# A change to a kernel

A Trainium2 kernel in raw Bass. Each change is traced through the code before it is run; then its result is given, and at the end why.

## The inputs

The reference program's inputs, by name, type and shape:

~~~text
x: float32 [4, 256, 128]
ctx_1024: float32 [4, 512, 128]
mask_1xSxS2_bk1: bool [1, 256, 512]
L0_xattn_Wq: float32 [128, 1024]
L0_xattn_bq: float32 [1024]
L0_xattn_Wk: float32 [128, 1024]
L0_xattn_bk: float32 [1024]
L0_xattn_Wv: float32 [128, 1024]
L0_xattn_bv: float32 [1024]
L0_xattn_Wo: float32 [1024, 128]
L0_xattn_bo: float32 [128]
L0_ffn_w_gate: float32 [128, 8]
L0_ffn_b_gate: float32 [8]
L0_ffn_W1: float32 [8, 128, 512]
L0_ffn_b1: float32 [8, 512]
L0_ffn_W2: float32 [8, 512, 128]
L0_ffn_b2: float32 [8, 128]
~~~

## The kernel

This version passes the check below. Parts that the changes do not touch are left out, as marked.

~~~python
from contextlib import ExitStack
import concourse.bass as bass
from concourse import mybir
from concourse.alu_op_type import AluOpType as ALU
ACT = mybir.ActivationFunctionType
AX = mybir.AxisListType
F32 = mybir.dt.float32
BF16 = mybir.dt.bfloat16
I32 = mybir.dt.int32
U8 = mybir.dt.uint8
P = 128
BANK = 512
TAIL = 64
MASKED = -1e30
HUGE = 3e38
EPS = 1e-5
def xattn_moe(nc, x, ctx_in, mask, Wq, bq, Wk, bk, Wv, bv, Wo, bo,
              w_gate, b_gate, W1, b1, W2, b2, out):
    B, S, D = x.shape
    SK = ctx_in.shape[1]
    HD = Wq.shape[1]
    DH = 64
    H = HD // DH
    E = w_gate.shape[1]
    F = W1.shape[2]
    QT = S // P
    NT = B * QT
    N = NT * P
    FT = HD // P
    HC = F // P
    SCALE = DH ** -0.5
# ... lines 32 to 37 stand in the diff
    with ExitStack() as stack:
        def sb(name, shape, dt=F32):
            return stack.enter_context(nc.sbuf_tensor(name, shape, dt))
        def sem(name):
            return stack.enter_context(nc.semaphore(name))
        banks = [stack.enter_context(nc.psum_tensor(f"bank{i}", [P, BANK], F32)) for i in range(8)]
        score_bank = [[banks[0], banks[1]], [banks[2], banks[3]]]
        turn_bank = [banks[4], banks[5]]
# ... lines 46 to 52 stand in the diff
        ctx_all = sb("ctx_all", [P, SK // P, D])
        wq_sb = sb("wq_sb", [P, HD])
        wk_sb = sb("wk_sb", [P, HD])
        wv_sb = sb("wv_sb", [P, HD])
# ... lines 57 to 61 left out
        bg_wide = sb("bg_wide", [P, 1, E])
# ... lines 63 to 65 left out
        ident = sb("ident", [P, P])
        ident_bf = sb("ident_bf", [P, P], BF16)
        ones = sb("ones", [P, P])
        ones_bf = sb("ones_bf", [P, P], BF16)
        before = sb("before", [P, P], BF16)
        minus_half = sb("minus_half", [P, NT])
        falling = sb("falling", [P, QT, E])
# ... lines 73 to 77 left out
        stats = sb("stats", [P, NT, nc.vector.BN_STATS_DIM])
        mean_var = sb("mean_var", [P, NT, nc.vector.BN_AGGR_DIM])
        var_eps = sb("var_eps", [P, NT])
        rstd = sb("rstd", [P, NT])
        normed = sb("normed", [P, NT, D])
# ... lines 83 to 92 left out
        ctx_T = sb("ctx_T", [P, BANK])
# ... lines 94 to 98 left out
        VO_BLOCKS = H * SK // P
        vo = sb("vo", [P, VO_BLOCKS, D])
# ... lines 101 to 105 left out
        stats2 = sb("stats2", [P, QT, nc.vector.BN_STATS_DIM])
        mean_var2 = sb("mean_var2", [P, QT, nc.vector.BN_AGGR_DIM])
        var_eps2 = sb("var_eps2", [P, QT])
        rstd2 = sb("rstd2", [P, QT])
        token_rows = sb("token_rows", [P, NT, ROW])
        normed2 = sb("normed2", [P, QT, D])
        normed2_T = sb("normed2_T", [P, S])
        logits = sb("logits", [P, QT, E])
        below_max = sb("below_max", [P, QT, E])
        exps = sb("exps", [P, QT, E])
        gate_neg_max = sb("gate_neg_max", [P, QT])
        gate_sum = sb("gate_sum", [P, QT])
        candidates = sb("candidates", [P, QT, E])
        chosen = sb("chosen", [P, QT])
        onehot = sb("onehot", [P, QT, E], BF16)
        seen = sb("seen", [P, E], BF16)
        ranks = sb("ranks", [P, QT, E])
        rank = sb("rank", [P, QT])
        row_of = sb("row_of", [P, NT], I32)
# ... lines 125 to 142 left out
        results = flat[:, TILES * (ROW + P + D):TILES * (ROW + P + 2 * D)].rearrange("p (t d) -> p t d", d=D)
        w1_stage = zero_padded[:, 0:3 * F].rearrange("p (i f) -> p i f", i=3)
        hidden = zero_padded[:, 3 * F:5 * F].rearrange("p (i f) -> p i f", i=2)
        b1_stage = sb("b1_stage", [P, 3, HC])
# ... lines 147 to 165 stand in the diff
        slot_ready, turned, turn_drained = sem("slot_ready"), sem("turned"), sem("turn_drained")
        staged, hid_filled, relu_done = sem("staged"), sem("hid_filled"), sem("relu_done")
        y_filled, plus_ready, result_ready, result_scattered = map(sem, ("y_filled", "plus_ready", "result_ready", "result_scattered"))
        tokens_ready = sem("tokens_ready")
        def semaphores(name):
            return {signal: sem(f"{name}_{signal}") for signal in (
                "ctx_loaded", "mask_ready", "filled", "drained", "odd_drained", "scored", "max_ready",
# ... lines 173 to 180 left out
        def steps(W):
            rotation = [work_bank, turn_bank[0], turn_bank[1]]
            turn = 0
            def rotating(stages):
                nonlocal turn
                for stage in stages:
                    yield "work", stage, rotation[turn % 3]
                    turn += 1
            keys = [("k", m) for m in range(0, FT, 1 if W == SK else 2)]
# ... lines 190 to 215 stand in the diff
                        if g == 0 and j == 1 and b >= 1:
                            yield "normalise", b - 1
                        if room:
                            yield "work", room.pop(0), work_bank
# ... lines 220 to 222 left out
                        if g == 0 and j == 1 and b >= 1:
                            yield "h_T", b - 1
                        if g == 0 and j == 0 and b >= 2:
                            yield "rank", b - 2
                        if room:
# ... lines 228 to 237 stand in the diff
                    yield "turn", held, 0
# ... lines 239 to 248 stand in the diff
                count += kind == "work"
                if kind == "work" and at == stage:
                    return count
# ... lines 252 to 258 stand in the diff
                             ctx_in.rearrange("(c r) k d -> r k c d", r=2)[r, SK - TAIL:SK, :, :]).then_inc(tail_loaded, 16)
            sp.dma_start(wk_sb[:], Wk).then_inc(wk_loaded, 16)
            sp.dma_start(wv_sb[:], Wv).then_inc(wv_loaded, 16)
            sp.dma_start(wo_sb[:], Wo.rearrange("(m p) d -> p m d", p=P)).then_inc(wo_loaded, 16)
            sp.dma_start(wg_sb[:], w_gate).then_inc(router_loaded, 16)
            sp.dma_start(bg_wide[:], b_gate.partition_broadcast(P).unsqueeze(1)).then_inc(router_loaded, 16)
            sp.wait_ge(more_consts, 2)
            sp.dma_start(regions[0:SPARE * P, :].rearrange("(t p) d -> p t d", p=P),
                         empty_row[:].to_broadcast([P, SPARE, ROW])).then_inc(regions_cleared, 16)
            sp.dma_start(regions[N:(E + 1) * N, :].rearrange("(t p) d -> p t d", p=P),
                         empty_row[:].to_broadcast([P, E * NT, ROW])).then_inc(regions_cleared, 16)
            sp.dma_start(w1_sb[:], W1.rearrange("e d f -> d e f")).then_inc(experts_loaded, 16)
            sp.dma_start(w2_sb[:].rearrange("p e (c d) -> p e c d", d=D),
                         W2.rearrange("e (c p) d -> p e c d", p=P)).then_inc(experts_loaded, 16)
            sp.dma_start(b2_wide[:], b2.partition_broadcast(P)).then_inc(experts_loaded, 16)
            sp.wait_ge(flag_ready, 1)
            flag = sp.value_load(short_flag[0:1, 0:1], min_val=0, max_val=1)
            with sp.If(flag == 0):
                for b in range(B):
                    if b:
                        sp.wait_ge(full["drained"], work_until(SK, ("ctx", b - 1)))
                    sp.dma_start(ctx_all[:], ctx_in[b].rearrange("(t p) d -> p t d", p=P)).then_inc(full["ctx_loaded"], 16)
            sp.wait_ge(table_ready, 1)
            sp.wait_ge(scattered, 16 * NT)
            for i in range(TILES):
                row = sp.value_load(first_row[0:1, i:i + 1], min_val=0, max_val=(E + 1) * N - P)
                sp.dma_start(tile_rows[:, i, :], regions[bass.ds(row, P), :]).then_inc(tile_loaded[i], 16)
        @block.gpsimd
        def _(pool):
            pool.memset(ident[:], 0.0).then_inc(cleared, 1)
            pool.memset(ones[:], 1.0).then_inc(consts_made, 1)
            pool.memset(minus_half[:], -0.5).then_inc(consts_made, 1)
            pool.wait_ge(cleared, 1)
# ... lines 292 to 302 stand in the diff
            pool.memset(empty_row[:, :, INDEX], float(N)).then_inc(more_consts, 1)
            pool.iota(falling[:], [[0, QT], [-1, E]], base=E, channel_multiplier=0,
                      allow_small_or_imprecise_dtypes=True).then_inc(more_consts, 1)
# ... lines 306 to 313 left out
            pool.memset(seen[:], 0.0).then_inc(more_consts, 1)
            pool.wait_ge(more_consts, 1)
            pool.affine_select(out=before[:], in_=ones_bf[:], compare_op=ALU.is_gt, fill=0.0, base=0,
# ... lines 317 to 334 stand in the diff
                HB = heads_a_bank(W)
                for j in range(QT):
                    hidden_keys = mask_u8[:, j, SK - W:SK].unsqueeze(1).to_broadcast([P, HB, W])
                    last = pool.tensor_scalar(mask_bias[:, j, :].rearrange("p (h w) -> p h w", w=W),
                                              hidden_keys, MASKED, None, ALU.mult)
                last.then_inc(signals["mask_ready"], 1)
                for kind, at, *rest in steps(W):
                    if kind == "inverse":
                        n, r = number(W, *at), rest[0]
                        pool.wait_ge(signals["inv_ready"], 2 * n + r + 1)
                        p = probs[:, n % 2, r, :].rearrange("p (h w) -> p h w", w=W)
                        inv = inv_sum[:, n % 2, r, 0:HB].unsqueeze(2).to_broadcast([P, HB, W])
                        pool.tensor_tensor(p, p, inv, ALU.mult).then_inc(signals["normalised"], 1)
# ... lines 348 to 351 left out
            pool.wait_ge(flag_ready, 1)
            flag = pool.value_load(short_flag[0:1, 0:1], min_val=0, max_val=1)
            with pool.If(flag == 1):
# ... lines 355 to 362 stand in the diff
                pool.wait_ge(tokens_ready, i + 1)
                pool.wait_ge(result_ready, i + 1)
                pool.indirect_dma_start(out=out_rows, out_offset=bass.IndirectOffsetOnAxis(ap=token_of[:, i:i + 1], axis=0),
# ... lines 366 to 382 left out
        def _(act):
            act.dma_start(bias_rows[0:FT, :], bq.rearrange("(m p) -> m p", p=P)).then_inc(biases_loaded, 16)
            act.dma_start(bias_rows[FT:2 * FT, :], bk.rearrange("(m p) -> m p", p=P)).then_inc(biases_loaded, 16)
            act.dma_start(bias_rows[2 * FT:3 * FT, :], bv.rearrange("(m p) -> m p", p=P)).then_inc(biases_loaded, 16)
            act.dma_start(bias_rows[3 * FT:NB, :], b1.rearrange("e (c p) -> (e c) p", p=P)).then_inc(biases_loaded, 16)
            act.dma_start(wq_sb[:], Wq).then_inc(wq_loaded, 16)
            act.dma_start(bo_wide[:], bo.partition_broadcast(P).unsqueeze(1)).then_inc(bo_loaded, 16)
# ... lines 390 to 398 stand in the diff
            def attention(W, signals):
                HB = heads_a_bank(W)
                width = SK if W == SK else B * W
                def exponentials(n, r):
                    act.wait_ge(signals["max_ready"], 2 * n + r + 1)
                    if n >= 2:
                        act.wait_ge(signals["turn_filled"], 2 * (n - 2) + r + 1)
# ... lines 406 to 410 left out
                    last.then_inc(signals["exp_done"], 1)
                def odd_heads(stage, bank, count):
                    act.wait_ge(signals["filled"], count)
# ... lines 414 to 422 left out
                    last.then_inc(signals["odd_drained"], 1)
                count = 0
# ... lines 425 to 433 left out
            act.wait_ge(flag_ready, 1)
            flag = act.value_load(short_flag[0:1, 0:1], min_val=0, max_val=1)
            with act.If(flag == 1):
# ... lines 437 to 443 stand in the diff
            def relu(i):
                act.wait_ge(hid_filled, i + 1)
                if i >= 2:
# ... lines 447 to 463 left out
        def _(pe):
            def queries(bank, b, m0):
                for m in range(m0, m0 + 2):
# ... lines 467 to 473 stand in the diff
                pe.wait_ge(normed_ready, i + 1)
# ... lines 475 to 514 stand in the diff
                count = turns = odd = 0
                free_when = {}
                count_at = {}
                def claim(bank, *reads):
                    for signal, value in free_when.get(id(bank), ()):
                        pe.wait_ge(signal, value)
                    free_when[id(bank)] = reads
                def work(stage, bank):
                    nonlocal count, odd
                    count += 1
                    count_at[stage] = count
                    kv = stage[0] in ("k", "v")
# ... lines 527 to 545 stand in the diff
                                             ctx_T[:, 0:width], start=True, stop=True)
                    elif stage[0] == "q":
                        last = queries(bank, *stage[1:])
                    else:
                        _, b, c = stage
                        if c == 0:
                            pe.wait_ge(signals["drained"], max(n for s, n in count_at.items() if s[0] == "v"))
                            pe.wait_ge(signals["odd_drained"], odd)
                            if b == 0:
                                pe.wait_ge(wo_loaded, 16)
                        for k in range(4):
                            blk = c * 4 + k
                            if W == SK:
                                h, t = blk // (SK // P), blk % (SK // P)
                                m, values = h // 2, kv_full[:, h // 2, h % 2, t * P:(t + 1) * P]
                            else:
                                m, values = blk, v_short[:, blk, b, :, :].rearrange("p r k -> p (r k)")
                            last = pe.matmul(bank[:, k * D:(k + 1) * D], values, wo_sb[:, m, :], start=True, stop=True)
                    last.then_inc(signals["filled"], 1)
                def score(b, j, g):
                    n = number(W, b, j, g)
                    if n == 0:
                        pe.wait_ge(consts_made, 4)
# ... lines 569 to 575 stand in the diff
                        bank = score_bank[n % 2][r]
                        if n >= 2:
                            pe.wait_ge(signals["exp_done"], 2 * (n - 2) + r + 1)
# ... lines 579 to 589 left out
                        last.then_inc(signals["scored"], 1)
# ... lines 591 to 599 left out
                def output(b, j, g):
                    if g == 0:
                        if b or j:
                            pe.wait_ge(x1_ready, b * QT + j)
                        if j == 0:
                            pe.wait_ge(signals["drained"], count_at["vo", b, 2 * groups(W) - 1])
                    base = 0 if W == SK else (b % 2) * 8
                    for r in range(2):
                        pe.wait_ge(signals["turn_drained"], turns - 1 + r)
# ... lines 609 to 613 left out
                    last.then_inc(signals["out_filled"], 1)
                for kind, at, *rest in steps(W):
                    if kind == "work":
                        work(at, rest[0])
                    elif kind == "score":
                        score(*at)
                    elif kind == "turn":
                        turn(*at, rest[0])
# ... lines 622 to 634 stand in the diff
            with pe.If(flag == 1):
# ... lines 636 to 649 stand in the diff
                pe.wait_ge(slot_ready, i + 1)
                pe.transpose(banks[4 + i % 2][:, 0:P], slot_normed[:, i, :], ident[:]).then_inc(turned, 1)
            def hidden_tile(i):
# ... lines 653 to 691 left out
        def _(dve):
            def chained(signal):
                links = 0
                def after(instruction):
                    nonlocal links
                    links += 1
                    instruction.then_inc(signal, 1)
                    dve.wait_ge(signal, links)
                return after
# ... lines 701 to 726 stand in the diff
                bias = bq_scaled[:, m:m + 2].unsqueeze(2).to_broadcast([P, 2, S])
# ... lines 728 to 789 stand in the diff
                count = 0
                after = chained(signals["dve_done"])
                def work(stage, bank):
                    nonlocal count
                    count += 1
                    dve.wait_ge(signals["filled"], count)
# ... lines 796 to 802 stand in the diff
                        bias = bias_T[0:DH, col:col + many].unsqueeze(2).to_broadcast([DH, many, width])
                        if W == SK:
                            to = kv_full[0:DH, stage[1]:stage[1] + 1, 0, :]
# ... lines 806 to 815 left out
                    elif stage[0] == "q":
                        last = drain_queries(bank, *stage[1:])
                    else:
                        _, b, c = stage
# ... lines 820 to 823 left out
                for kind, at, *rest in steps(W):
# ... lines 825 to 837 left out
                    elif kind == "turn":
                        turns += 1
                        dve.wait_ge(signals["turn_filled"], turns)
                        dve.tensor_copy(probs_T[:, rest[0], :], turn_bank[rest[0]][:]).then_inc(signals["turn_drained"], 1)
                    elif kind == "inverse":
                        n, r = number(W, *at), rest[0]
                        dve.wait_ge(signals["exp_done"], 2 * n + r + 1)
                        dve.reciprocal(inv_sum[:, n % 2, r, 0:HB], row_sum[:, n % 2, r, 0:HB]).then_inc(signals["inv_ready"], 1)
                    elif kind == "out":
                        b, j, g = at
                        if g == groups(W) - 1:
                            if b == 0 and j == 0:
                                dve.wait_ge(x_bo_ready, 1)
                            dve.wait_ge(signals["out_filled"], number(W, *at) + 1)
                            dve.scalar_tensor_tensor(out=token_rows[:, b * QT + j, 0:D], in0=out_bank[:, 0:D],
# ... lines 853 to 861 stand in the diff
                        drain_normed(at)
                    elif kind == "logits":
                        choose(at, after)
                    elif kind == "rank":
                        place(at, after)
            dve.wait_ge(flag_ready, 1)
            flag = dve.value_load(short_flag[0:1, 0:1], min_val=0, max_val=1)
            with dve.If(flag == 1):
# ... lines 870 to 883 stand in the diff
            after(dve.tensor_tensor(pairs[:], tiles_of[:].unsqueeze(1).to_broadcast([1, E, E]), upto[:], ALU.mult))
            after(dve.tensor_reduce(end_of[:], pairs[:], AX.X, ALU.add))
            after(dve.tensor_tensor(passed[:], tile_index[:], end_of[:].unsqueeze(1).to_broadcast([1, TILES, E]), ALU.is_ge))
# ... lines 887 to 892 left out
            dve.scalar_tensor_tensor(out=first_row[:], in0=first_f[:], scalar=-float(P), in1=row_f[:], op0=ALU.mult,
                                     op1=ALU.add).then_inc(table_ready, 1)
# ... lines 895 to 959 left out
~~~

## The check

Each version is built for the chip and then run in the instruction-level simulator with its race detector on. The run must end, and the outputs must be finite and agree with the reference within bounds. A version can fail by a data race, a semaphore race, a deadlock, NaN or inf, wrong values, a read of memory that it has not written, or a refusal by the build. The simulator fills memory that was never written with NaN and refuses most reads of bytes that still belong to an earlier tile. The race detector takes semaphore waits and drains, with what follows from them, as order. Queue order serves between TensorE's matmuls and transposes, except in the row-tile case below; on another engine it does not order a compute instruction's write after an earlier compute instruction's read, whatever the distance. It also counts as data races, when nothing orders them, two engines on one PSUM bank and 32-partition quadrant, reads included; two matmuls from different row tiles of one tiling mode into one bank and quadrant; and two Pool instructions in which different Q7 cores both read or both write the same 16 partitions, the cores being counted from each operand's start partition. A wait on an engine's compute instruction covers its earlier compute instructions. Most reads of SBUF or PSUM bytes last written under another tensor's name are refused, padding included.

## Change 1, to the kernel above

~~~diff
--- before.py
+++ after.py
@@ -32,6 +32,7 @@
     MEAN, RSTD, PROB, INDEX = D, D + 1, D + 2, D + 3
     ROW = D + 4
     TILES = NT + E - 1
+    ROUTED = [[QT * b + j for j in range(QT)] for b in range(B - 1)] + [[QT * (B - 1) + j] for j in range(QT)]
     SPARE = TILES - NT
     DVE_ZEROS = FT * SK * 5 // 8
     assert D == P and FT * 2 == H and QT == 2 and F == BANK and SPARE * P <= N
@@ -46,7 +47,8 @@
         work_bank = banks[6]
         out_bank = banks[7]
         x_bank = turn_bank
-        q0_bank = banks[0:4]
+        q0_bank = banks[0:3]
+        tail_bank = banks[3]
         x_tok = sb("x_tok", [P, B, QT, D])
         mask_u8 = sb("mask_u8", [P, QT, SK], U8)
         ctx_tail = sb("ctx_tail", [P, 2, D])
@@ -147,19 +149,23 @@
         token_of = sb("token_of", [P, TILES], I32)
         out_rows = out.rearrange("b s d -> (b s) d")
         regions = nc.dram_tensor("regions", [(E + 1) * N, ROW], F32).ap()
-        x_loaded, mask_loaded, tail_loaded, biases_loaded = map(sem, ("x_loaded", "mask_loaded", "tail_loaded", "biases_loaded"))
+        x_loaded = [sem("x_loaded0"), sem("x_loaded1")]
+        mask_loaded, tail_loaded, biases_loaded = map(sem, ("mask_loaded", "tail_loaded", "biases_loaded"))
         wq_loaded, wk_loaded, wv_loaded, wo_loaded, bo_loaded = map(sem, ("wq_loaded", "wk_loaded", "wv_loaded", "wo_loaded", "bo_loaded"))
         router_loaded, experts_loaded = sem("router_loaded"), sem("experts_loaded")
         cleared, consts_made, more_consts = sem("cleared"), sem("consts_made"), sem("more_consts")
         var_ready, rstd_ready, normed_ready, x_bo_ready = map(sem, ("var_ready", "rstd_ready", "normed_ready", "x_bo_ready"))
+        tail_filled, tail_drained = sem("tail_filled"), sem("tail_drained")
         bias_filled, bias_ready, flag_filled = sem("bias_filled"), sem("bias_ready"), sem("flag_filled")
         x_filled, x_drained, q0_filled, q0_drained = map(sem, ("x_filled", "x_drained", "q0_filled", "q0_drained"))
         far_min_ready, flag_ready, zeros_ready = sem("far_min_ready"), sem("flag_ready"), sem("zeros_ready")
         dve_done = sem("dve_done")
         x1_ready = sem("x1_ready")
         var2_ready, rstd2_ready, h_ready = sem("var2_ready"), sem("rstd2_ready"), sem("h_ready")
-        router_filled, router_drained = sem("router_filled"), sem("router_drained")
+        normed2_filled, normed2_drained, logits_filled, logits_drained, ranks_filled, ranks_drained = map(
+            sem, ("normed2_filled", "normed2_drained", "logits_filled", "logits_drained", "ranks_filled", "ranks_drained"))
         gate_max_ready, gate_sum_ready = sem("gate_max_ready"), sem("gate_sum_ready")
+        counts_filled = sem("counts_filled")
         onehot_ready, seen_ready, rows_ready, table_ready = map(sem, ("onehot_ready", "seen_ready", "rows_ready", "table_ready"))
         regions_cleared, scattered = sem("regions_cleared"), sem("scattered")
         tile_loaded = [sem(f"tile_loaded{i}") for i in range(TILES)]
@@ -190,26 +196,28 @@
             values = [("v", m) for m in range(0, FT, 1 if W == SK else 2)]
             held = None
             for b in range(B):
+                room = []
                 if W == SK:
-                    room = []
                     yield from rotating([("ctx", b)] + values + [("vo", b, c) for c in range(2 * groups(W))] + keys)
-                    if b:
-                        yield from rotating([("q", b, m) for m in range(0, FT, 2)])
+                    yield from rotating([("q", b, m) for m in range(0, FT, 2)][-1 if b == 0 else 0:])
+                elif b == 0:
+                    yield from rotating(keys + [("q", 0, FT - 2)])
                 else:
                     room = [("vo", b, 0), ("vo", b, 1)] + [("q", b + 1, m) for m in range(0, FT, 2) if b + 1 < B]
-                    if b == 0:
-                        yield from rotating([("ctx", 0)] + keys)
                 for j in range(QT):
                     for g in range(groups(W)):
                         now = (b, j, g)
                         yield "score", now
+                        if W != SK and b == 0 and j == 1:
+                            yield from rotating(values + [("vo", 0, 0), ("vo", 0, 1)])
                         yield "exp", now, 0
+                        yield "exp", now, 1
                         if W != SK and b == 0 and j == 0:
-                            yield from rotating(values[:2])
-                            yield "exp", now, 1
-                            yield from rotating(values[2:])
-                        else:
-                            yield "exp", now, 1
+                            yield from rotating([("q", 1, m) for m in range(0, FT, 2)])
+                            yield "inverse", now, 0
+                            yield "inverse", now, 1
+                            held = now
+                            continue
                         if held:
                             yield "turn", held, 0
                             yield "turn", held, 1
@@ -228,10 +236,15 @@
                             yield "work", room.pop(0), turn_bank[0]
                         if g == 0 and j == 0 and b >= 1 and W != SK:
                             yield "ln2", b - 1
+                        if g == 0 and j == 1 and b == B - 1:
+                            yield "ln2", b
+                            yield "logits", b - 1
+                            yield "normalise", b
+                            yield "h_T", b
                         yield "inverse", now, 1
                         if room:
                             yield "work", room.pop(0), turn_bank[1]
-                        if g == 0 and j == 1 and b >= 1:
+                        if g == 0 and j == 1 and 1 <= b < B - 1:
                             yield "logits", b - 1
                         held = now
                 if W == SK or b == B - 1:
@@ -239,10 +252,13 @@
                     yield "turn", held, 1
                     if b == B - 1:
                         yield "rank", b - 1
+                        yield "logits", b
                     yield "out", held
                     if b < B - 1:
                         yield "ln2", b
                     held = None
+            yield "rank", B - 1
+            yield "ln2", B
         def work_until(W, stage):
             count = 0
             for kind, at, *_ in steps(W):
@@ -252,7 +268,9 @@
         block = stack.enter_context(nc.Block())
         @block.sync
         def _(sp):
-            sp.dma_start(x_tok[:], x.rearrange("b (p j) d -> p b j d", j=QT)).then_inc(x_loaded, 16)
+            for i in range(2):
+                sp.dma_start(x_tok[:, 2 * i:2 * i + 2, :, :],
+                             x.rearrange("b (p j) d -> p b j d", j=QT)[:, 2 * i:2 * i + 2, :, :]).then_inc(x_loaded[i], 16)
             sp.dma_start(mask_u8[:], mask[0].rearrange("(p j) k -> p j k", j=QT)).then_inc(mask_loaded, 16)
             for r in range(2):
                 sp.dma_start(ctx_tail[r * TAIL:(r + 1) * TAIL, :, :],
@@ -292,11 +310,13 @@
             pool.affine_select(out=ident[:], in_=ident[:], compare_op=ALU.not_equal, fill=1.0, base=0,
                                pattern=[[-1, P]], channel_multiplier=1).then_inc(consts_made, 1)
             pool.memset(zero_padded[:, 0:FT * SK], 0.0).then_inc(zeros_ready, 1)
+            pool.wait_ge(consts_made, 3)
+            for i in range(2):
+                c = slice(i * NT // 2, (i + 1) * NT // 2)
+                pool.wait_ge(var_ready, i + 1)
+                pool.tensor_tensor(rstd[:, c], var_eps[:, c], minus_half[:, c], ALU.pow).then_inc(rstd_ready, 1)
+            pool.tensor_copy(ident_bf[:], ident[:]).then_inc(consts_made, 1)
             pool.memset(zero_padded[:, FT * SK + DVE_ZEROS:2 * FT * SK], 0.0).then_inc(zeros_ready, 1)
-            pool.wait_ge(consts_made, 3)
-            pool.wait_ge(var_ready, 1)
-            pool.tensor_tensor(rstd[:], var_eps[:], minus_half[:], ALU.pow).then_inc(rstd_ready, 1)
-            pool.tensor_copy(ident_bf[:], ident[:]).then_inc(consts_made, 1)
             pool.memset(empty_row[:], 0.0).then_inc(cleared, 1)
             pool.memset(ones_bf[:], 1.0).then_inc(more_consts, 1)
             pool.wait_ge(cleared, 2)
@@ -317,18 +337,20 @@
                                pattern=[[1, P]], channel_multiplier=-1).then_inc(more_consts, 1)
             pool.affine_select(out=upto[:], in_=ones[0:1, 0:E * E].rearrange("p (e k) -> p e k", k=E), compare_op=ALU.is_ge,
                                fill=0.0, base=0, pattern=[[1, E], [-1, E]], channel_multiplier=0).then_inc(more_consts, 1)
-            pool.wait_ge(x_loaded, 16)
+            pool.wait_ge(x_loaded[0], 16)
+            pool.wait_ge(x_loaded[1], 16)
             pool.wait_ge(bo_loaded, 16)
             pool.tensor_tensor(x_bo[:], x_tok[:].rearrange("p b j d -> p (b j) d"), bo_wide[:].to_broadcast([P, NT, D]),
                                ALU.add).then_inc(x_bo_ready, 1)
-            def second_deviation(b):
-                pool.wait_ge(var2_ready, b + 1)
-                pool.tensor_tensor(rstd2[:], var_eps2[:], minus_half[:, 0:QT], ALU.pow).then_inc(rstd2_ready, 1)
-            def scatter_rows(b):
-                if b == 0:
+            def second_deviation(k):
+                n = len(ROUTED[k])
+                pool.wait_ge(var2_ready, k + 1)
+                pool.tensor_tensor(rstd2[:, 0:n], var_eps2[:, 0:n], minus_half[:, 0:n], ALU.pow).then_inc(rstd2_ready, 1)
+            def scatter_rows(k):
+                if k == 0:
                     pool.wait_ge(regions_cleared, 32)
-                pool.wait_ge(rows_ready, b + 1)
-                for t in range(QT * b, QT * (b + 1)):
+                pool.wait_ge(rows_ready, k + 1)
+                for t in ROUTED[k]:
                     pool.indirect_dma_start(out=regions, out_offset=bass.IndirectOffsetOnAxis(ap=row_of[:, t:t + 1], axis=0),
                                             in_=token_rows[:, t, :], in_offset=None).then_inc(scattered, 16)
             def attention(W, signals):
@@ -355,8 +377,7 @@
                 attention(TAIL, short)
             with pool.Else():
                 attention(SK, full)
-            second_deviation(B - 1)
-            scatter_rows(B - 1)
+            scatter_rows(B)
             def scatter_result(i):
                 pool.wait_ge(tile_loaded[i], 16)
                 pool.tensor_copy(token_of[:, i:i + 1], tile_rows[:, i, INDEX:INDEX + 1]).then_inc(tokens_ready, 1)
@@ -390,9 +411,9 @@
             for i in range(2):
                 act.wait_ge(x_filled, i + 1)
                 act.activation(normed_T[:, i * BANK:(i + 1) * BANK], x_bank[i][:], ACT.Copy).then_inc(x_drained, 1)
-            def gate_sums(b):
-                act.wait_ge(gate_max_ready, b + 1)
-                for j in range(QT):
+            def gate_sums(k):
+                act.wait_ge(gate_max_ready, k + 1)
+                for j in range(len(ROUTED[k])):
                     last = act.activation(exps[:, j, :], logits[:, j, :], ACT.Exp, bias=gate_neg_max[:, j:j + 1],
                                           accum_out=gate_sum[:, j:j + 1])
                 last.then_inc(gate_sum_ready, 1)
@@ -437,7 +458,7 @@
                 attention(TAIL, short)
             with act.Else():
                 attention(SK, full)
-            gate_sums(B - 1)
+            gate_sums(B)
             def turned_rows(i):
                 act.wait_ge(turned, i + 1)
                 act.activation(rows_T[:, i * P:(i + 1) * P], banks[4 + i % 2][:, 0:P], ACT.Copy).then_inc(turn_drained, 1)
@@ -467,7 +488,12 @@
                     last = pe.matmul(bank[:, (m - m0) * S:(m - m0 + 1) * S], wq_sb[:, m * P:(m + 1) * P],
                                      normed_T[:, b * S:(b + 1) * S], start=True, stop=True)
                 return last
+            def warm_up(products):
+                for _ in range(products):
+                    last = pe.matmul(out_bank[:, 0:P], ones[:], ones[:], start=True, stop=True)
+                return last
             pe.wait_ge(consts_made, 3)
+            warm_up(8)
             pe.wait_ge(biases_loaded, 64)
             pe.transpose(work_bank[:, 0:NB], bias_rows[:], ident[0:NB, 0:NB]).then_inc(bias_filled, 1)
             for i in range(2):
@@ -475,40 +501,46 @@
                 for t in range(4):
                     last = pe.transpose(x_bank[i][:, t * P:(t + 1) * P], normed[:, i * 4 + t, :], ident[:])
                 last.then_inc(x_filled, 1)
+                if i == 0:
+                    pe.wait_ge(tail_loaded, 32)
+                    for t in range(2):
+                        last = pe.transpose(tail_bank[:, t * P:(t + 1) * P], ctx_tail[:, t, :], ident[:])
+                    last.then_inc(tail_filled, 1)
             pe.wait_ge(far_min_ready, 1)
             pe.matmul(out_bank[0:1, 0:1], far_min[:], ones[:, 0:1], start=True, stop=True).then_inc(flag_filled, 1)
             pe.wait_ge(wq_loaded, 16)
-            for i in range(FT // 2):
+            for i in range(FT // 2 - 1):
                 pe.wait_ge(x_drained, 1)
                 queries(q0_bank[i], 0, 2 * i).then_inc(q0_filled, 1)
             pe.wait_ge(x_drained, 2)
             pe.wait_ge(bias_ready, 1)
-            def transpose_rows(b):
-                pe.wait_ge(h_ready, b + 1)
-                for j in range(QT):
+            pe.wait_ge(tail_drained, 1)
+            def transpose_rows(k):
+                pe.wait_ge(h_ready, k + 1)
+                for j in range(len(ROUTED[k])):
                     last = pe.transpose(work_bank[:, j * P:(j + 1) * P], normed2[:, j, :], ident[:])
-                last.then_inc(router_filled, 1)
-            def gate_logits(b):
-                if b == 0:
+                last.then_inc(normed2_filled, 1)
+            def gate_logits(k):
+                if k == 0:
                     pe.wait_ge(router_loaded, 32)
-                pe.wait_ge(router_drained, 3 * b + 1)
-                for j in range(QT):
+                pe.wait_ge(normed2_drained, k + 1)
+                for j in range(len(ROUTED[k])):
                     last = pe.matmul(work_bank[:, j * E:(j + 1) * E], normed2_T[:, j * P:(j + 1) * P], wg_sb[:],
                                      start=True, stop=True)
-                last.then_inc(router_filled, 1)
-            def expert_ranks(b):
-                if b == 0:
+                last.then_inc(logits_filled, 1)
+            def expert_ranks(k):
+                if k == 0:
                     pe.wait_ge(more_consts, 10)
-                pe.wait_ge(onehot_ready, b + 1)
-                if b:
-                    pe.wait_ge(seen_ready, b)
-                for j in range(QT):
+                pe.wait_ge(onehot_ready, k + 1)
+                if k:
+                    pe.wait_ge(seen_ready, k)
+                for j in range(len(ROUTED[k])):
                     ranked = work_bank[:, j * E:(j + 1) * E]
                     pe.matmul(ranked, before[:], onehot[:, j, :], start=True, stop=False)
                     for i in range(j):
                         pe.matmul(ranked, ones_bf[:], onehot[:, i, :], start=False, stop=False)
                     last = pe.matmul(ranked, ones_bf[:], seen[:], start=False, stop=True)
-                last.then_inc(router_filled, 1)
+                last.then_inc(ranks_filled, 1)
             def attention(W, signals):
                 HB = heads_a_bank(W)
                 width = SK if W == SK else B * W
@@ -527,19 +559,15 @@
                     odd += kv
                     claim(bank, (signals["drained"], count), *([(signals["odd_drained"], odd)] if kv else []))
                     if stage[0] == "ctx":
-                        if W == SK:
-                            pe.wait_ge(signals["ctx_loaded"], 16 * (stage[1] + 1))
-                            for t in range(SK // P):
-                                last = pe.transpose(bank[:, t * P:(t + 1) * P], ctx_all[:, t, :], ident[:])
-                        else:
-                            pe.wait_ge(tail_loaded, 32)
-                            for t in range(2):
-                                last = pe.transpose(bank[:, t * P:(t + 1) * P], ctx_tail[:, t, :], ident[:])
+                        pe.wait_ge(signals["ctx_loaded"], 16 * (stage[1] + 1))
+                        for t in range(SK // P):
+                            last = pe.transpose(bank[:, t * P:(t + 1) * P], ctx_all[:, t, :], ident[:])
                     elif kv:
                         weights = wk_sb if stage[0] == "k" else wv_sb
                         if stage[1] == 0:
                             pe.wait_ge(wk_loaded if stage[0] == "k" else wv_loaded, 16)
-                            pe.wait_ge(signals["drained"], max(n for s, n in count_at.items() if s[0] == "ctx"))
+                            if W == SK:
+                                pe.wait_ge(signals["drained"], max(n for s, n in count_at.items() if s[0] == "ctx"))
                         for i in range(BANK // width):
                             m = stage[1] + i
                             last = pe.matmul(bank[:, i * width:(i + 1) * width], weights[:, m * P:(m + 1) * P],
@@ -569,7 +597,7 @@
                         pe.wait_ge(signals["mask_ready"], 1)
                     if g == 0 and j == 0:
                         if b == 0:
-                            pe.wait_ge(q0_drained, FT // 2)
+                            pe.wait_ge(q0_drained, FT // 2 - 1)
                         pe.wait_ge(signals["drained"], max(n for s, n in count_at.items() if s[0] == "k" or s[:2] == ("q", b)))
                         pe.wait_ge(signals["odd_drained"], odd)
                     for r in range(2):
@@ -622,13 +650,13 @@
                     elif kind == "out":
                         output(*at)
                     elif kind == "h_T":
-                        claim(work_bank, (router_drained, 3 * at + 1))
+                        claim(work_bank, (normed2_drained, at + 1))
                         transpose_rows(at)
                     elif kind == "logits":
-                        claim(work_bank, (router_drained, 3 * at + 2))
+                        claim(work_bank, (logits_drained, at + 1))
                         gate_logits(at)
                     elif kind == "rank":
-                        claim(work_bank, (router_drained, 3 * at + 3))
+                        claim(work_bank, (ranks_drained, at + 1))
                         expert_ranks(at)
             pe.wait_ge(flag_ready, 1)
             flag = pe.value_load(short_flag[0:1, 0:1], min_val=0, max_val=1)
@@ -636,14 +664,15 @@
                 attention(TAIL, short)
             with pe.Else():
                 attention(SK, full)
-            pe.wait_ge(router_drained, 3 * (B - 1))
-            transpose_rows(B - 1)
-            gate_logits(B - 1)
-            pe.wait_ge(router_drained, 3 * (B - 1) + 2)
-            expert_ranks(B - 1)
-            pe.wait_ge(router_drained, 3 * B)
-            pe.wait_ge(seen_ready, B)
-            pe.matmul(work_bank[0:1, 0:E], ones_bf[:, 0:1], seen[:], start=True, stop=True).then_inc(router_filled, 1)
+            warm_up(8)
+            pe.wait_ge(ranks_drained, B)
+            transpose_rows(B)
+            gate_logits(B)
+            pe.wait_ge(logits_drained, B + 1)
+            expert_ranks(B)
+            pe.wait_ge(ranks_drained, B + 1)
+            pe.wait_ge(seen_ready, B + 1)
+            pe.matmul(work_bank[0:1, 0:E], ones_bf[:, 0:1], seen[:], start=True, stop=True).then_inc(counts_filled, 1)
             def turn_rows(i):
                 if i >= 2:
                     pe.wait_ge(turn_drained, i - 1)
@@ -701,26 +730,33 @@
             after = chained(dve_done)
             dve.memset(zero_padded[:, FT * SK:FT * SK + DVE_ZEROS], 0.0).then_inc(zeros_ready, 1)
             x_flat = x_tok[:].rearrange("p b j d -> p (b j) d")
-            dve.wait_ge(x_loaded, 16)
-            for t in range(NT):
-                last = dve.bn_stats(stats[:, t, :], x_flat[:, t, :])
-            after(last)
-            for t in range(NT):
-                last = dve.bn_aggr(mean_var[:, t, :], stats[:, t, :])
-            after(last)
-            dve.tensor_scalar(var_eps[:], mean_var[:, :, 1], EPS, None, ALU.add).then_inc(var_ready, 1)
+            for i in range(2):
+                tiles = range(i * NT // 2, (i + 1) * NT // 2)
+                dve.wait_ge(x_loaded[i], 16)
+                for t in tiles:
+                    last = dve.bn_stats(stats[:, t, :], x_flat[:, t, :])
+                after(last)
+                for t in tiles:
+                    last = dve.bn_aggr(mean_var[:, t, :], stats[:, t, :])
+                after(last)
+                c = slice(tiles[0], tiles[-1] + 1)
+                dve.tensor_scalar(var_eps[:, c], mean_var[:, c, 1], EPS, None, ALU.add).then_inc(var_ready, 1)
+            def normalise_half(i):
+                dve.wait_ge(rstd_ready, i + 1)
+                for t in range(i * NT // 2, (i + 1) * NT // 2):
+                    last = dve.tensor_scalar(normed[:, t, :], x_flat[:, t, :], mean_var[:, t, 0:1], rstd[:, t:t + 1],
+                                             ALU.subtract, ALU.mult)
+                last.then_inc(normed_ready, 1)
+            normalise_half(0)
             dve.wait_ge(mask_loaded, 16)
             dve.tensor_reduce(far_min[:], mask_u8[:, :, 0:SK - TAIL], AX.XY, ALU.min).then_inc(far_min_ready, 1)
             dve.wait_ge(bias_filled, 1)
             dve.tensor_copy(bias_T[:], work_bank[:, 0:NB]).then_inc(bias_ready, 1)
-            dve.wait_ge(rstd_ready, 1)
-            for t in range(NT):
-                last = dve.tensor_scalar(normed[:, t, :], x_flat[:, t, :], mean_var[:, t, 0:1], rstd[:, t:t + 1],
-                                         ALU.subtract, ALU.mult)
-                if t % 4 == 3:
-                    last.then_inc(normed_ready, 1)
+            normalise_half(1)
             dve.wait_ge(bias_ready, 1)
             dve.tensor_scalar(bq_scaled[:], bias_T[:, 0:FT], SCALE, None, ALU.mult).then_inc(bias_ready, 1)
+            dve.wait_ge(tail_filled, 1)
+            dve.tensor_copy(ctx_T[:, 0:B * TAIL], tail_bank[:, 0:B * TAIL]).then_inc(tail_drained, 1)
             dve.wait_ge(flag_filled, 1)
             dve.tensor_scalar(short_flag[:], out_bank[0:1, 0:1], float(P), None, ALU.is_equal).then_inc(flag_ready, 1)
             def drain_queries(bank, b, m):
@@ -728,62 +764,66 @@
                 return dve.scalar_tensor_tensor(out=q_T[:, b % 2, m:m + 2, :], in0=bank[:].rearrange("p (m s) -> p m s", s=S),
                                                 scalar=SCALE, in1=bias, op0=ALU.mult, op1=ALU.add)
             dve.wait_ge(bias_ready, 2)
-            for i in range(FT // 2):
+            for i in range(FT // 2 - 1):
                 dve.wait_ge(q0_filled, i + 1)
                 drain_queries(q0_bank[i], 0, 2 * i).then_inc(q0_drained, 1)
-            def second_statistics(b):
-                for j in range(QT):
-                    dve.wait_ge(x1_ready, QT * b + j + 1)
-                    last = dve.bn_stats(stats2[:, j, :], token_rows[:, QT * b + j, 0:D])
-                return last
-            def second_aggregate():
-                for j in range(QT):
+            def second_statistics(k, after):
+                for j, t in enumerate(ROUTED[k]):
+                    dve.wait_ge(x1_ready, t + 1)
+                    last = dve.bn_stats(stats2[:, j, :], token_rows[:, t, 0:D])
+                after(last)
+                for j in range(len(ROUTED[k])):
                     last = dve.bn_aggr(mean_var2[:, j, :], stats2[:, j, :])
-                return last
-            def second_variance():
-                dve.tensor_scalar(var_eps2[:], mean_var2[:, :, 1], EPS, None, ALU.add).then_inc(var2_ready, 1)
-            def second_normalise(b):
-                dve.wait_ge(rstd2_ready, b + 1)
-                if b:
-                    dve.wait_ge(router_filled, 3 * (b - 1) + 1)
-                for j in range(QT):
-                    last = dve.tensor_scalar(normed2[:, j, :], token_rows[:, QT * b + j, 0:D], mean_var2[:, j, 0:1],
+                after(last)
+                n = len(ROUTED[k])
+                dve.tensor_scalar(var_eps2[:, 0:n], mean_var2[:, 0:n, 1], EPS, None, ALU.add).then_inc(var2_ready, 1)
+            def second_normalise(k):
+                dve.wait_ge(rstd2_ready, k + 1)
+                if k:
+                    dve.wait_ge(normed2_filled, k)
+                for j, t in enumerate(ROUTED[k]):
+                    last = dve.tensor_scalar(normed2[:, j, :], token_rows[:, t, 0:D], mean_var2[:, j, 0:1],
                                              rstd2[:, j:j + 1], ALU.subtract, ALU.mult)
                 last.then_inc(h_ready, 1)
-                dve.tensor_copy(token_rows[:, QT * b:QT * (b + 1), MEAN], mean_var2[:, :, 0])
-                dve.tensor_copy(token_rows[:, QT * b:QT * (b + 1), RSTD], rstd2[:])
-            def drain_normed(b):
-                dve.wait_ge(router_filled, 3 * b + 1)
-                dve.tensor_copy(normed2_T[:], work_bank[:, 0:S]).then_inc(router_drained, 1)
-            def wide(column):
-                return column.unsqueeze(2).to_broadcast([P, QT, E])
-            def choose(b, after):
-                if b == 0:
+                t, n = ROUTED[k][0], len(ROUTED[k])
+                dve.tensor_copy(token_rows[:, t:t + n, MEAN], mean_var2[:, 0:n, 0])
+                dve.tensor_copy(token_rows[:, t:t + n, RSTD], rstd2[:, 0:n])
+            def drain_normed(k):
+                n = len(ROUTED[k])
+                dve.wait_ge(normed2_filled, k + 1)
+                dve.tensor_copy(normed2_T[:, 0:n * P], work_bank[:, 0:n * P]).then_inc(normed2_drained, 1)
+            def wide(column, n):
+                return column[:, 0:n].unsqueeze(2).to_broadcast([P, n, E])
+            def choose(k, after):
+                n = len(ROUTED[k])
+                if k == 0:
                     dve.wait_ge(more_consts, 10)
                     dve.wait_ge(router_loaded, 32)
-                dve.wait_ge(router_filled, 3 * b + 2)
-                dve.tensor_tensor(logits[:], work_bank[:, 0:QT * E].rearrange("p (j e) -> p j e", e=E),
-                                  bg_wide[:].to_broadcast([P, QT, E]), ALU.add).then_inc(router_drained, 1)
-                dve.wait_ge(router_drained, 3 * b + 2)
-                dve.tensor_reduce(gate_neg_max[:], logits[:], AX.X, ALU.max, negate=True).then_inc(gate_max_ready, 1)
-                dve.wait_ge(gate_max_ready, b + 1)
-                after(dve.tensor_tensor(below_max[:], logits[:], wide(gate_neg_max[:]), ALU.add))
-                after(dve.scalar_tensor_tensor(out=candidates[:], in0=below_max[:], scalar=0.0, in1=falling[:],
-                                               op0=ALU.is_equal, op1=ALU.mult))
-                after(dve.tensor_reduce(chosen[:], candidates[:], AX.X, ALU.max))
-                dve.tensor_tensor(onehot[:], falling[:], wide(chosen[:]), ALU.is_equal).then_inc(onehot_ready, 1)
-                dve.wait_ge(gate_sum_ready, b + 1)
-                after(dve.reciprocal(token_rows[:, QT * b:QT * (b + 1), PROB], gate_sum[:]))
-            def place(b, after):
-                dve.wait_ge(router_filled, 3 * b + 3)
-                dve.tensor_tensor(ranks[:], work_bank[:, 0:QT * E].rearrange("p (j e) -> p j e", e=E), onehot[:],
-                                  ALU.mult).then_inc(router_drained, 1)
-                dve.wait_ge(router_drained, 3 * b + 3)
-                after(dve.tensor_reduce(rank[:], ranks[:], AX.X, ALU.add))
-                dve.scalar_tensor_tensor(out=row_of[:, QT * b:QT * (b + 1)], in0=chosen[:], scalar=float(N), in1=rank[:],
+                dve.wait_ge(logits_filled, k + 1)
+                dve.tensor_tensor(logits[:, 0:n, :], work_bank[:, 0:n * E].rearrange("p (j e) -> p j e", e=E),
+                                  bg_wide[:].to_broadcast([P, n, E]), ALU.add).then_inc(logits_drained, 1)
+                dve.wait_ge(logits_drained, k + 1)
+                dve.tensor_reduce(gate_neg_max[:, 0:n], logits[:, 0:n, :], AX.X, ALU.max, negate=True).then_inc(gate_max_ready, 1)
+                dve.wait_ge(gate_max_ready, k + 1)
+                after(dve.tensor_tensor(below_max[:, 0:n, :], logits[:, 0:n, :], wide(gate_neg_max, n), ALU.add))
+                after(dve.scalar_tensor_tensor(out=candidates[:, 0:n, :], in0=below_max[:, 0:n, :], scalar=0.0,
+                                               in1=falling[:, 0:n, :], op0=ALU.is_equal, op1=ALU.mult))
+                after(dve.tensor_reduce(chosen[:, 0:n], candidates[:, 0:n, :], AX.X, ALU.max))
+                dve.tensor_tensor(onehot[:, 0:n, :], falling[:, 0:n, :], wide(chosen, n), ALU.is_equal).then_inc(onehot_ready, 1)
+            def place(k, after):
+                t, n = ROUTED[k][0], len(ROUTED[k])
+                dve.wait_ge(gate_sum_ready, k + 1)
+                after(dve.reciprocal(token_rows[:, t:t + n, PROB], gate_sum[:, 0:n]))
+                dve.wait_ge(ranks_filled, k + 1)
+                dve.tensor_tensor(ranks[:, 0:n, :], work_bank[:, 0:n * E].rearrange("p (j e) -> p j e", e=E),
+                                  onehot[:, 0:n, :], ALU.mult).then_inc(ranks_drained, 1)
+                dve.wait_ge(ranks_drained, k + 1)
+                after(dve.tensor_reduce(rank[:, 0:n], ranks[:, 0:n, :], AX.X, ALU.add))
+                dve.scalar_tensor_tensor(out=row_of[:, t:t + n], in0=chosen[:, 0:n], scalar=float(N), in1=rank[:, 0:n],
                                          op0=ALU.mult, op1=ALU.add).then_inc(rows_ready, 1)
-                after(dve.tensor_tensor(seen[:], seen[:], onehot[:, 0, :], ALU.add))
-                dve.tensor_tensor(seen[:], seen[:], onehot[:, 1, :], ALU.add).then_inc(seen_ready, 1)
+                for j in range(n - 1):
+                    after(dve.tensor_tensor(seen[:], seen[:], onehot[:, j, :], ALU.add))
+                dve.tensor_tensor(seen[:], seen[:], onehot[:, n - 1, :], ALU.add).then_inc(seen_ready, 1)
             def attention(W, signals):
                 HB = heads_a_bank(W)
                 width = SK if W == SK else B * W
@@ -796,7 +836,7 @@
                     if stage[0] == "ctx":
                         last = dve.tensor_copy(ctx_T[:, 0:width], bank[:, 0:width])
                     elif stage[0] in ("k", "v"):
-                        if count == 2:
+                        if stage[1] == 0:
                             dve.wait_ge(zeros_ready, 3)
                         many = BANK // width
                         col = (FT if stage[0] == "k" else 2 * FT) + stage[1]
@@ -853,9 +893,7 @@
                                                      scalar=dead_row[:, j:j + 1], in1=x_bo[:, b * QT + j, :],
                                                      op0=ALU.add, op1=ALU.add).then_inc(x1_ready, 1)
                     elif kind == "ln2":
-                        after(second_statistics(at))
-                        after(second_aggregate())
-                        second_variance()
+                        second_statistics(at, after)
                     elif kind == "normalise":
                         second_normalise(at)
                     elif kind == "h_T":
@@ -870,14 +908,11 @@
                 attention(TAIL, short)
             with dve.Else():
                 attention(SK, full)
-            after(second_statistics(B - 1))
-            after(second_aggregate())
-            second_variance()
-            second_normalise(B - 1)
-            drain_normed(B - 1)
-            choose(B - 1, after)
-            place(B - 1, after)
-            dve.wait_ge(router_filled, 3 * B + 1)
+            second_normalise(B)
+            drain_normed(B)
+            choose(B, after)
+            place(B, after)
+            dve.wait_ge(counts_filled, 1)
             after(dve.tensor_copy(counts[:], work_bank[0:1, 0:E]))
             after(dve.tensor_tensor(pairs[:], counts[:].unsqueeze(2).to_broadcast([1, E, E]), thresholds[:], ALU.is_gt))
             after(dve.tensor_reduce(tiles_of[:], pairs[:], AX.X, ALU.add))
~~~

### Trace

**Step 1. The hunks in order.**
- `ROUTED` is new. With B = 4 (the x load is cut into two pairs of batches) and QT = 2 it is [[0,1],[2,3],[4,5],[6],[7]], five routing chunks.
- `q0_bank` shrinks to banks 0 to 2, and bank 3 becomes `tail_bank`.
- Semaphores: `x_loaded` becomes a pair. `tail_filled`/`tail_drained` are added. The router pair splits into one pair per stage, plus `counts_filled`.
- `steps`: the short path loses its "ctx" stage, q(0, 6) moves into the steps, and q(1), values and vo(0) move. Late "ln2", "normalise", "h_T", "logits" and "rank" entries are added.
- SP: two x loads. Pool: rstd in halves, and sized second deviation and scatters.
- ACT: `gate_sums(k)` is sized, with a tail call for B.
- PE: `warm_up(8)` twice into `out_bank[:, 0:P]`, tail transposes, and new router signals.
- DVE: halved statistics, the tail copy, sized router code, the reciprocal moved to `place`, and a changed `zeros_ready` test.

**Step 2. x and rstd halves.** DVE waits `x_loaded[i]` and computes statistics for tiles 0–3, then 4–7, incrementing `var_ready` each time. Pool waits 1 and 2 and writes `rstd[:, 0:4]`, then `rstd[:, 4:8]`. `normalise_half(i)` waits `rstd_ready` i+1. Pool needs `minus_half`, covered by `pool.wait_ge(consts_made, 3)`: the fourth increment (`ident_bf`) is issued only after that wait, so 3 means ones, minus_half and ident. Does a cycle form? PE does the bias transposes before the x transposes, and DVE reaches `bias_filled` after half 0, which needs nothing from PE. The order closes.

**Step 3. Tail context.** PE waits `tail_loaded` 32 and transposes two 128-column blocks into bank 3. DVE waits `tail_filled` 1 and copies 256 columns to `ctx_T`. Bank 3 is later `score_bank[1][1]`, and `ctx_T` is read by the k stages. PE passes `pe.wait_ge(tail_drained, 1)` before attention, so both uses come after the copy. On the full path DVE rewrites `ctx_T` only after a `filled` that PE issues later than that wait.

**Step 4. First queries.** FT = 8, so three products go to banks 0–2, and `q0_drained` is waited at 3 in score (0,0,0). The fourth, ("q",0,6), comes from `steps`. On the full path the slice `[-1:]` gives just that one. The score test `s[:2] == ("q", b)` includes it in the `drained` wait. No gap here.

**Step 5. Short path, batch 0.** Keys 0, 2, 4, 6 and q(0,6) take work, turn0, turn1, work, turn0. At j = 0: score, both exps, q(1,·), both inverses, `continue`. At j = 1: score, values, vo(0,0), vo(0,1), exps, then turns of the held step. vo with c = 0 waits for the largest v count, and all four v are already in `count_at`. q(1) writes `q_T[:, 1]`, which had no earlier reader. DVE now waits `zeros_ready` 3 when `stage[1] == 0`, which covers k(0) as the first work. ACT's corresponding lines (414–422) are left out, so whether they test a count cannot be told.

**Step 6. Router chunks: buffers reused.** Trip k = 3 sits at b = 3, j = 1: normalise 2, h_T 2, then ln2 3, logits 2, normalise 3, h_T 3.
- Does ln2 3 overwrite `mean_var2` under the first of normalise 2's two trailing copies, the MEAN copy that reads it? `after(last)` on the later bn_stats waits on a newer DVE instruction, which covers both.
- Does normalise 3 overwrite `normed2` early? It waits `normed2_filled` 3, from the chunk 2 transposes.
- Does the chunk 3 drain overwrite `normed2_T` under the gate matmul of chunk 2? `choose(2)` already waited `logits_filled` 3.

At the end, rank 2 precedes logits 3, and rank 3 precedes `choose(B)`. So `chosen`, `onehot` and `gate_sum` are consumed before they are rewritten. The moved reciprocal waits `gate_sum_ready` k+1 and comes before `rows_ready`, so the scatters read a finished PROB. Scatter count: 2+2+2+1+1 = 8 = NT, matching SP's wait.

**Step 7. First warm_up.** It reads `ones` after `consts_made` 3 and writes bank 7. The flag matmul that follows is another full-row TensorE write, for which queue order serves. No other engine has touched bank 7 by then. Operands are fp32 in SBUF with a PSUM output of 128 columns, which is legal.

**Step 8. Second warm_up.** After attention PE runs

`warm_up(8)`
`pe.wait_ge(ranks_drained, B)`

with `warm_up` writing `out_bank[:, 0:P]`. The question is who last reads bank 7. DVE does, at "out" for (3,1): it waits `out_filled`, then runs `scalar_tensor_tensor(... in0=out_bank[:, 0:D] ...).then_inc(x1_ready, 1)`, which brings `x1_ready` to 8.

The last steps are: turn, turn, rank 2, logits 3, out (3,1), rank 3, ln2 4. PE's waits from that out onward:
- `output(3,1,g)`: at most `x1_ready` 7, the read of the previous output. Its printed `turn_drained` waits concern the probability copies.
- rank 3: `claim(work_bank, ...)` waits what the preceding claim of that bank stored, (logits_drained, 4). `expert_ranks(3)` waits `onehot_ready` 4 and `seen_ready` 3.
- ln2: PE has no branch for it.

Does any of these follow DVE's read? `logits_drained` 4 and `onehot_ready` 4 come from `choose(3)`, which DVE runs at "logits", before "out". `seen_ready` 3 comes from `place(2)`, earlier still. None covers the DVE instruction that raises `x1_ready` to 8.

**Step 9. Could a later wait rescue it?** `ranks_drained` 4 comes from `place(3)`, which DVE runs after the out drain, and so it would cover the read. But it stands after the eight matmuls. The value-load branches are per engine and carry no printed barrier. The full path ends with the same step order, with (3,1,7) as the draining group, so both branches are exposed. The Trainium skill's PSUM page says that engines touching one bank and quadrant at once collide and the hardware does not arbitrate. Here the bytes overlap as well: columns 0–127 on all partitions.

**Step 10. Remaining places.** `transpose_rows(B)` follows `ranks_drained` 4. `gate_logits(4)` waits `normed2_drained` 5, and `expert_ranks(4)` waits `logits_drained` 5. The count matmul waits `ranks_drained` 5 and `seen_ready` 5, and DVE waits `counts_filled` 1. Every wait found has an increment that does not depend on it, so no deadlock shows.

**Step 11. Weighing.** The ordering gap on bank 7 exists on every schedule, because it is a missing wait and not a matter of timing: PE's warm-up writes against DVE's read of the last attention output. The unseen ACT zero wait is only a possible second race. The forecast is a data race report on `out_bank` near the end of attention. Damaged x1 values for the last token tile would be the consequence if it were not reported.

Verdict before the run: it fails with a data race (chance of passing: 5 in 100).

### Result

The version failed with a data race.

~~~text
PsumBankConflict: PSUM bank conflict (core 0): PE WRITE(bank7) and the earlier DVE READ(bank7) both use PSUM bank 7, partitions 0-31, and nothing orders them: the earlier instruction is DVE instruction #202 and engine PE is only synchronized with DVE instructions through #201.
Prior Instruction I-6345 : DVE TensorScalarPtr wait:S[short_out_filled]>=8 out=[dt.float32@token_rows_set+924:[[1056, 128], [1, 128]]] in=[dt.float32@bank7_set:[[512, 128], [1, 128]], dt.float32@dead_row_set+1:[[2, 128], [1, 1]], dt.float32@x_bo_set+896:[[1024, 128], [1, 128]]] op0=AluOpType.add reverse0=False op1=AluOpType.add reverse1=False apply_transpose=False is_tensor_scalar_addr=False is_scalar_tensor_tensor=True is_tensor_tensor_scan=False negate_second_output=False  update:S[x1_ready]++1
Current Instruction I-4824 :  PE Matmult out=[dt.float32@bank7_set:[[512, 128], [1, 128]]] in=[dt.float32@ones_set:[[128, 128], [1, 128]], dt.float32@ones_set:[[128, 128], [1, 128]]] start_tensor_calc=True stop_tensor_calc=True tile_size=(128, 128) tile_position=(0, 0) 
~~~

## Trying a fix

Step 8 found this fault. The message's DVE instruction #202 is the last attention drain, reading bank 7 and incrementing `x1_ready`; the PE Matmult is the second `warm_up(8)`, synchronized only through #201. PE needs `x1_ready` at NT, i.e. 8, before those products; waiting there keeps them ahead of `ranks_drained`.

~~~diff
--- before.py
+++ after.py
@@ -665,4 +665,5 @@
             with pe.Else():
                 attention(SK, full)
+            pe.wait_ge(x1_ready, NT)
             warm_up(8)
             pe.wait_ge(ranks_drained, B)
~~~

Each of the NT = 8 attention outputs raises `x1_ready` once, so the wait covers the last DVE read of bank 7 on both branches. That drain needs only `out_filled`, which PE has already signalled, so no deadlock should follow. The first warm-up precedes any other use of bank 7. What remains is a fault hidden behind this one, in the routing tail, the full path or the left-out ACT lines; that risk is moderate to small. Chance of passing: 84 in 100.

The patched version passed the check.

The run confirms that the wait removes the reported conflict and that no other fault shows; the patched version was not run on a chip. The patch cures the fault: the warm-up stays, and PE now follows the last reader of bank 7. It gives up any overlap of those products with that drain. Placing `warm_up(8)` after `pe.wait_ge(ranks_drained, B)` would also give the order, since `place(3)` raises that count and follows the drain on DVE.

## Why change 1 failed

The rule is the check's: two engines on one PSUM bank and quadrant need an order. Before the change no warm-up wrote bank 7 there, so PE needed no wait for its last reader at that place. A chip would be exposed too: the Trainium skill's PSUM page says a TensorE write colliding with a VectorE read raises an error and spoils the read. The overlap itself was not run.

The trace in hindsight. The forecast was right, by the right cause. Step 8 decided it, by listing PE's waits after out (3,1) and finding none that follows the DVE read. Step 9 rightly saw that `ranks_drained` 4 comes too late. The counts recompute: five routing chunks, eight scatters, `x1_ready` 7 at the last output.

The message shows the fault on the short path only, by `short_out_filled` at 8. The full-path claim in step 9 follows from the same tail of `steps`, but no message shows it, and the damage to values in step 11 was not seen either. Step 5 left ACT's zero wait open because lines 414–422 are left out; the patched version passed with it untouched. The trace named no certain second fault.

To carry over. When filler matmuls are added to a PSUM bank, find the reads and writes that other engines make in the quadrants of that bank which the fillers write, and check that each is ordered before the first filler or after the last. A wait that stands after the fillers does not order an earlier read before them.
